# A change to a kernel

A Trainium2 kernel in raw Bass. Each change is traced through the code before it is run; then its result is given, and at the end why.

## The inputs

From the reference program:

~~~python
kernel_name = 'mk_gnn_ffn_d2_gnn_r8_8cd1f0'
~~~

The reference program's inputs, by name, type and shape:

~~~text
x: float32 [6250, 256]
src: int32 [206250]
dst: int32 [206250]
L0_gnn_W: float32 [256, 256]
L0_gnn_a_left: float32 [8, 32]
L0_gnn_a_right: float32 [8, 32]
L0_ffn_W_gat: float32 [256, 16]
L0_ffn_att_src: float32 [4, 4]
L0_ffn_att_dst: float32 [4, 4]
L0_ffn_b_gat: float32 [16]
L0_ffn_ln_gamma: float32 [16]
L0_ffn_ln_beta: float32 [16]
L0_ffn_W1: float32 [4, 256, 512]
L0_ffn_b1: float32 [4, 512]
L0_ffn_W2: float32 [4, 512, 256]
L0_ffn_b2: float32 [4, 256]
L0_ffn_edge_index: int32 [2, 131072]
L1_gnn_weight: float32 [4, 256, 64]
L1_gnn_att_src: float32 [1, 4, 64]
L1_gnn_att_dst: float32 [1, 4, 64]
L1_gnn_bias: float32 [256]
L1_ffn_router_w: float32 [8, 256]
L1_ffn_w1: float32 [8, 682, 256]
L1_ffn_w2: float32 [8, 256, 682]
L1_ffn_w3: float32 [8, 682, 256]
~~~

## The kernel

This version passes the check below. Parts that the changes do not touch are left out, as marked.

~~~python
from contextlib import ExitStack
import concourse.bass as bass
from concourse import mybir
ALU = mybir.AluOpType
ACT = mybir.ActivationFunctionType
AX = mybir.AxisListType
F32 = mybir.dt.float32
I32 = mybir.dt.int32
ds = bass.ds
P = 128
N = 6250
D = 256
NT = 49
NR = NT * P
NTP = 50
NP = NTP * P
# ... lines 17 to 35 left out
    def __init__(self, name, E, F, RS):
        self.name, self.E, self.F, self.RS = name, E, F, RS
        self.RING, self.RU = RS // SLOTS, RS // UNIT
        self.total = P * F
        self.rows = self.total // ROW + 2
        self.max_slots = E + E // P + NT * (CH + 2 * UNIT) + 3 * RS
class Scope:
    def __init__(self, nc, tag, keep=None):
        self.nc, self.tag, self.st, self.sems = nc, tag, ExitStack(), []
        self.keep = keep or self.st
    def __enter__(self):
        return self
    def __exit__(self, *a):
        if self.sems and a[0] is None:
            for x in self.sems:
                self.nc.gpsimd.sem_clear(x)
            self.nc.all_engine_barrier()
        return self.st.__exit__(*a)
    def sb(self, name, shape, dt=F32):
        return self.st.enter_context(self.nc.sbuf_tensor(f"{self.tag}_{name}", shape, dt))
    def ps(self, name, shape, dt=F32):
        return self.st.enter_context(self.nc.psum_tensor(f"{self.tag}_{name}", shape, dt))
    def sem(self, name):
        self.sems.append(self.st.enter_context(self.nc.semaphore(f"{self.tag}_{name}")))
        return self.sems[-1]
    def pool_sem(self, name):
        return self.keep.enter_context(self.nc.semaphore(f"{self.tag}_{name}"))
class Count:
    def __init__(self, sem, base=0):
        self.sem, self.base, self.n = sem, base, 0
    def inc(self, ins, by=1):
        ins.then_inc(self.sem, by)
        self.n += by
        return ins
    def wait(self, eng):
        eng.wait_ge(self.sem, self.base + self.n)
    def link(self, eng, ins):
        self.inc(ins)
        self.wait(eng)
# ... lines 75 to 92 left out
        self.bufs, self.turned, self.sign, self.ident = bufs, turned, sign, ident
        self.cmp_done, self.in_psum, self.copied = cmp_done, turned_in_psum, copied
        self.at = []
# ... lines 96 to 177 left out
class ListSort:
    def __init__(self, cfg, key, payload, clamp, words, firsts, copies):
        self.cfg, self.key, self.payload, self.clamp = cfg, key, payload, clamp
        self.words, self.firsts, self.copies = words, firsts, copies
    def allocate(self, s, S, turned=None):
# ... lines 183 to 187 left out
        self.ids_ready, self.stored, self.ids_stored = s.sem("ids_ready"), s.sem("stored"), s.sem("ids_stored")
# ... lines 189 to 191 left out
    def load(self, eng):
        F, E = self.cfg.F, self.cfg.E
        full, rest = E // F, E % F
# ... lines 195 to 200 left out
    def store(self, nc, eng):
        F = self.cfg.F
# ... lines 203 to 236 left out
            def _(sp):
                ls.load(sp)
                ls.store(nc, sp)
                ls.wait_words(sp)
            @block.vector
            def _(dve):
                ls.clear(dve)
                ls.pack(dve)
                ls.so.vector(dve)
                ls.separate(dve)
            @block.tensor
            def _(pe):
                ls.so.tensor(pe)
            @block.scalar
            def _(act):
                ls.so.scalar(act)
# ... lines 253 to 255 left out
def rank_nodes(nc, ls, starts, inv, info, ell, S, after=None, done=0, storing=False, beside=None, zero=None):
# ... lines 257 to 259 left out
    U, NG = 7, NT // 7
# ... lines 261 to 264 left out
    with Scope(nc, f"rank{cfg.name}", S["keep"]) as s:
# ... lines 266 to 295 left out
        ridx, win, slots = s.sb("ridx", [P, 1], I32), s.sb("win", [P, ROW], I32), s.sb("slots", [P, WIN], I32)
        wshift, wpick = s.sb("wshift", [P, WIN + 8]), [s.sb(f"wpick{i}", [P, WIN + 8]) for i in range(2)]
        empty = s.sb("empty", [P, 2 * cfg.RS], I32)
        made, loaded, searched, qready = s.sem("made"), s.sem("loaded"), s.sem("searched"), s.sem("qready")
        got_row = [s.pool_sem(f"got_row{i}") for i in range(2)]
        counted, startd, st_stored, near_made = s.sem("counted"), s.sem("startd"), s.sem("st_stored"), s.sem("near_made")
# ... lines 302 to 306 left out
        info_done, info_stored, sp_passed, act_passed, self_stored = s.sem("info_done"), s.sem("info_stored"), s.sem("sp_passed"), s.sem("act_passed"), s.sem("self_stored")
        win_step, win_ready, win_full, win_stored, pool_passed, empty_done, stage_stored = [s.sem(n) for n in
            ("win_step", "win_ready", "win_full", "win_stored", "pool_passed", "empty_done", "stage_stored")]
# ... lines 310 to 325 left out
        with nc.Block() as block:
            @block.sync
            def _(sp):
# ... lines 329 to 353 left out
                with sp.Fori(0, left) as i:
# ... lines 355 to 362 left out
                    with sp.Fori(0, n) as w:
                        sp.wait_ge(win_full, w0 + w + 1)
                        sp.sem_inc(sp_passed, 1)
                        sp.dma_start(ell[:, ds(nc.s_assert_within(c0 + (w * WIN + 1), 0, cfg.max_slots - WIN, skip_runtime_bounds_check_because="a window's slots lie within the list's"), WIN)],
                                     slots[:, :]).then_inc(win_stored, 16)
                        sp.wait_ge(win_stored, (w0 + w + 1) * 16)
                        sp.sem_inc(sp_passed, 1)
                last = sp.value_load(inf[0:1, I_C0 + NT:I_C0 + NT + 1], min_val=1, max_val=cfg.max_slots - 2 * cfg.RS)
                sp.wait_ge(made, 5)
                sp.dma_start(ell[:, ds(last, 2 * cfg.RS)], empty[:, :]).then_inc(empty_done, 16)
                sp.wait_ge(empty_done, 16)
                if beside:
                    beside.last_sync(sp)
# ... lines 376 to 381 stand in the diff
                          allow_small_or_imprecise_dtypes=True).then_inc(made, 1)
                pool.memset(empty[:, :], DUMMY).then_inc(made, 1)
                pool.memset(stage[:, :], DUMMY).then_inc(made, 1)
                rows = words.rearrange("(r c) -> r c", c=COARSE)
                if beside:
                    beside.gpsimd(pool, 0)
                pool.wait_ge(qready, 1)
                for i in range(2 * NSEARCH):
                    if i >= 2:
                        pool.wait_ge(counted, (i - 1) * HALF)
                    for v in range(HALF):
                        t = i * HALF + v
                        pool.indirect_dma_start(out=row[i % 2][:, v * COARSE:(v + 1) * COARSE], out_offset=None, in_=rows,
                                                in_offset=bass.IndirectOffsetOnAxis(ap=qi[:, t:t + 1], axis=0)).then_inc(got_row[i % 2], 16)
                if beside:
                    beside.gpsimd(pool, 1)
                def starts_of(g):
                    for t in range(g * U, g * U + U):
                        pool.indirect_dma_start(out=start_g[:, t:t + 1], out_offset=None, in_=starts.rearrange("(n a) -> n a", a=1),
                                                in_offset=bass.IndirectOffsetOnAxis(ap=node_i[:, R0 + t:R0 + t + 1], axis=0)).then_inc(got_start[g % 2], 16)
                def windows_of(g):
# ... lines 403 to 405 left out
                    for u in range(U):
                        pool.indirect_dma_start(out=wide[g % 2][:, u * ROW:(u + 1) * ROW], out_offset=None, in_=copies.rearrange("c (r w) -> (c r) w", w=ROW),
                                                in_offset=bass.IndirectOffsetOnAxis(ap=widx[:, g * U + u:g * U + u + 1], axis=0)).then_inc(got_wide[g % 2], 16)
                def ranks_of(g):
                    for t in range(g * U, g * U + U):
                        pool.indirect_dma_start(out=inv.rearrange("(n a) -> n a", a=1), in_=rank_i[:, t:t + 1], in_offset=None,
                                                out_offset=bass.IndirectOffsetOnAxis(ap=node_i[:, R0 + t:R0 + t + 1], axis=0)).then_inc(inv_set, 16)
# ... lines 413 to 440 left out
            def _(dve):
# ... lines 442 to 554 left out
                def take(g):
# ... lines 556 to 560 left out
                    for k, (by, n) in enumerate(((4, 66), (2, 64), (1, 63))):
# ... lines 562 to 564 left out
                        ins = dve.tensor_tensor(dst[:, :, 0:n], src[:, :, 0:n], shift[:, :, 0:n], ALU.add)
# ... lines 566 to 679 left out
    S = {"ident": outer.sb("ident", [P, P]), "sign": outer.sb("sign", [P, 8]), "keep": outer.st}
# ... lines 681 to 683 left out
        made, step = s.sem("made"), s.sem("step")
        with nc.Block() as block:
            @block.gpsimd
            def _(pool):
                pool.memset(S["ident"][:, :], 0.0).then_inc(made, 1)
                pool.iota(pi[:, :], [[0, 1]], base=0, channel_multiplier=1).then_inc(made, 1)
                pool.wait_ge(made, 2)
                pool.affine_select(out=S["ident"][:, :], in_=S["ident"][:, :], compare_op=ALU.not_equal, fill=1.0, base=0,
                                   pattern=[[-1, P]], channel_multiplier=1).then_inc(made, 1)
            @block.vector
            def _(dve):
                dve.wait_ge(made, 3)
                st = Count(step)
                st.link(dve, dve.tensor_scalar(sh[:, :], pi[:, :], 1, None, ALU.logical_shift_left))
                st.link(dve, dve.tensor_tensor(sh[:, :], sh[:, :], pi[:, :], ALU.bitwise_xor))
                for r in range(8):
                    st.inc(dve.tensor_scalar(g[:, r:r + 1], sh[:, :], r, 1, ALU.logical_shift_right, ALU.bitwise_and))
                st.wait(dve)
                st.link(dve, dve.tensor_copy(gf[:, :], g[:, :]))
                st.link(dve, dve.tensor_scalar(S["sign"][:, :], gf[:, :], -2.0, 1.0, ALU.mult, ALU.add))
    return S
class Stream:
    def __init__(self, nc, s, cfg, RW, table, ell, info):
        self.nc, self.cfg, self.RW, self.table, self.ell, self.info = nc, cfg, RW, table, ell, info
        self.inf = s.sb("info", [1, INFO], I32)
        self.idx = [s.sb(f"idx{i}", [P, SLOTS], I32) for i in range(cfg.RING)]
        self.ring = s.sb("ring", [P, cfg.RS * RW])
        self.info_in, self.start_pool, self.ready, self.taken = s.sem("info_in"), s.sem("start_pool"), s.sem("ready"), s.sem("taken")
        self.idx_in = [s.sem(f"idx_in{i}") for i in range(cfg.RING)]
        self.got = [s.pool_sem(f"got{i}") for i in range(cfg.RING)]
        self.sp_passed, self.dve_passed, self.act_passed = s.sem("sp_passed"), s.sem("dve_passed"), s.sem("act_passed")
# ... lines 715 to 760 left out
    def __init__(self, parts=()):
        self.parts = parts
        self.cuts = []
        for ls, lo, hi, first, last in parts:
            n = last - first
            self.cuts.append([lo + (hi - lo) * i // n for i in range(n + 1)])
# ... lines 767 to 817 left out
        st = Stream(nc, s, cfg, RW, table, ell, info)
# ... lines 819 to 824 left out
        const, tstep, added, cstep, tail = s.sem("const"), s.sem("tstep"), s.sem("added"), s.sem("cstep"), s.sem("tail")
        scored, probs, blank, used = s.sem("scored"), s.sem("probs"), s.sem("blank"), s.sem("used")
# ... lines 827 to 831 left out
            def _(sp):
                st.sync(sp)
            @block.gpsimd
            def _(pool):
                st.gpsimd(pool)
# ... lines 837 to 978 left out
        st = Stream(nc, s, cfg, RW, table, ell, info)
# ... lines 980 to 982 left out
        weighted, summed = s.sb("weighted", [P, SJ * CW]), s.sb("summed", [P, CW])
# ... lines 984 to 991 left out
            def _(sp):
                st.sync(sp)
            @block.gpsimd
            def _(pool):
                st.gpsimd(pool)
# ... lines 997 to 1080 left out
            def _(pe):
                pe.wait_ge(ffn.weights_in, ffn.nweights * 16)
                with pe.Fori(0, NTP // 2) as b:
                    ffn.tensor(pe, b)
# ... lines 1085 to 1120 left out
    EX, HID, TB = 4, 512, 2
    def __init__(self, xt, w1, b1, w2, b2, y, S):
        self.xt_d, self.w1_d, self.b1_d, self.w2_d, self.b2_d, self.y_d, self.S = xt, w1, b1, w2, b2, y, S
    def allocate(self, nc, s):
        EX, HID = self.EX, self.HID
        self.nc = nc
        self.xt = s.sb("xt", [P, 2 * 2 * P])
        self.w1 = s.sb("w1", [P, EX * 2 * HID])
        self.w2 = s.sb("w2", [P, EX * 4 * D])
        self.b1, self.b2 = s.sb("b1", [P, EX * 4]), s.sb("b2", [P, EX * D])
        self.ht = s.sb("ht", [P, EX * 4 * 2 * P])
        self.ysb = s.sb("ysb", [P, 2 * EX * D])
        self.hp, self.yp = s.ps("hp", [P, self.TB * 4 * P]), s.ps("yp", [P, 2 * EX * D])
        self.weights_in, self.xt_in, self.h_made, self.gelu = s.sem("weights_in"), s.sem("xt_in"), s.sem("h_made"), s.sem("gelu")
        self.y_made, self.y_copied, self.y_stored, self.xt_used = [s.sem(n) for n in ("y_made", "y_copied", "y_stored", "xt_used")]
# ... lines 1136 to 1167 left out
        W = self.EX * D
# ... lines 1169 to 1173 left out
        HID = self.HID
# ... lines 1175 to 1203 left out
U = 5
ROUNDS = NTP // U
HT = NTP // 2
def choose(dve, st, score, E, tri, work, prob):
    gt, eq, rank, keep, mx = work
# ... lines 1209 to 1220 left out
    def __init__(self, nc, k, H, C, x_in, x_out, table, weights, agg=None, inv=None, extra=None):
        self.nc, self.k, self.H, self.C, self.W = nc, k, H, C, H * C + 2 * H if k < 3 else EX
        self.x_in, self.x_out, self.table, self.weights, self.agg, self.inv, self.extra = x_in, x_out, table, weights, agg, inv, extra
        self.steps = ROUNDS + 2
    def allocate(self, s, S):
        k, W = self.k, self.W
        self.ident = S["ident"]
        self.x = [s.sb(f"x{i}", [P, U * D]) for i in range(self.XB)]
        self.xn, self.xt = [s.sb(f"xn{i}", [P, U * D]) for i in range(2)], [s.sb(f"xt{i}", [P, U * D]) for i in range(2)]
# ... lines 1230 to 1244 left out
        self.st = Count(self.step)
# ... lines 1246 to 1278 left out
        k, wc3, weights, w_in = self.k, self.wc3, self.weights, self.w_in
# ... lines 1280 to 1353 left out
        k, H, C, wc3, st = self.k, self.H, self.C, self.wc3, self.st
# ... lines 1355 to 1365 left out
        for kc in range(2 if k < 3 else 0):
# ... lines 1367 to 1371 left out
        st = self.st
# ... lines 1373 to 1376 left out
        keep = self.keep[:, :, :]
# ... lines 1378 to 1405 left out
        st, z, keep = self.st, self.z, self.keep[:, :, :]
# ... lines 1407 to 1414 left out
        st.inc(dve.tensor_copy(self.extra["rank"][:, a:b, :], self.rank[:, :, :]))
# ... lines 1416 to 1423 left out
        st.link(dve, dve.tensor_tensor(self.extra["gate"][:, a:b, :], prob, all_columns(z), ALU.mult))
# ... lines 1425 to 1429 left out
        k, st = self.k, self.st
# ... lines 1431 to 1472 left out
        k, W = self.k, self.W
# ... lines 1474 to 1513 left out
        k, W = self.k, self.W
# ... lines 1515 to 1548 left out
            def _(sp):
                dn.first_sync(sp)
                for j in range(dn.steps):
                    dn.sync(sp, j)
                dn.last_sync(sp)
            @block.gpsimd
            def _(pool):
                dn.gpsimd(pool, 0)
                dn.gpsimd(pool, 1)
            @block.vector
            def _(dve):
                dn.first_vector(dve)
                for j in range(dn.steps):
                    dn.vector(dve, j)
                    if j == HT // U + 2:
                        dn.gate(dve, 0)
                dn.gate(dve, 1)
            @block.tensor
            def _(pe):
                for j in range(dn.steps):
                    dn.tensor(pe, j)
            @block.scalar
            def _(act):
                for j in range(dn.steps):
                    dn.scalar(act, j)
                    if j == HT // U + 2:
                        dn.gate_scalar(act, 0)
                dn.gate_scalar(act, 1)
def prepare(nc, x, x0, tables, zeroed, S):
    with Scope(nc, "prep") as s:
# ... lines 1579 to 1581 left out
        cleared, filled, stored, step = s.sem("cleared"), s.sem("filled"), s.sem("stored"), s.sem("step")
        rest = N - (NT - 1) * P
        n = 0
        with nc.Block() as block:
            @block.vector
            def _(dve):
                dve.memset(z[:, :], 0.0).then_inc(cleared, 1)
                st = Count(step)
                for e, (t, H) in zip(empty, tables):
                    RW = t.shape[1]
                    st.link(dve, dve.memset(e[:, :], 0.0))
                    st.link(dve, dve.memset(e[:, RW - 2 * H:RW - H], NEG))
                dve.sem_inc(filled, 1)
            @block.sync
            def _(sp):
# ... lines 1597 to 1607 left out
                sp.wait_ge(filled, 1)
                for e, (t, H) in zip(empty, tables):
                    st.inc(sp.dma_start(t[DUMMY:DUMMY + 1, :], e[:, :]), 16)
                st.wait(sp)
EX = 8
HID = 682
HJ = 6
# ... lines 1615 to 1637 stand in the diff
        self.w1, self.w2, self.w3, self.w13t, self.w2t, self.ident = w1, w2, w3, w13t, w2t, ident
        self.parts = 3 * EX
        self.segs = [(0, 1)] + [(1 + i * 4, 4) for i in range((NT - 1) // 4)]
# ... lines 1641 to 1671 left out
    def turn(self, pe, p):
        e, q = p // 3, p % 3
        piece = [P] * (HJ - 1) + [HR]
# ... lines 1675 to 1677 left out
        if q < 2:
            for kc in range(2):
                for j, m in enumerate(piece):
                    at = kc * self.KC + j * P
                    mm = pe.transpose(self.ps[:, at:at + m], self.n13[q][0:m, j * D + kc * P:j * D + (kc + 1) * P], self.ident[0:m, 0:m])
        else:
            for j, m in enumerate(piece):
                for c in range(2):
                    mm = pe.transpose(self.ps[0:m, j * D + c * P:j * D + (c + 1) * P], self.n2[:, c * HID + j * P:c * HID + j * P + m], self.ident[:, :])
        mm.then_inc(self.turned, 1)
    def keep(self, act, p):
# ... lines 1689 to 1698 left out
        else:
# ... lines 1700 to 1704 left out
            act.dma_start(self.w2t[e, :, 0:5 * D], self.t2[:, 0:5 * D]).then_inc(self.t2_stored, 16)
            act.dma_start(self.w2t[e, 0:HR, 5 * D:6 * D], self.t2[0:HR, 5 * D:6 * D]).then_inc(self.t2_stored, 16)
        if e + 1 < EX:
            self.load(act, e + 1, q)
    def end_scalar(self, act):
# ... lines 1710 to 1716 stand in the diff
        real, fake, below, ones = s.sb("real", [P, NTP]), s.sb("fake", [P, NTP]), s.sb("below", [P, P]), s.sb("ones", [P, P])
        sel, run, per = s.sb("sel", [P, EX, NTP]), s.sb("run", [P, EX, NTP]), s.sb("per", [P, EX])
        sums = s.ps("sums", [P, 2 * EX])
        tiles_i, tiles, ends, base = s.sb("tiles_i", [P, EX], I32), s.sb("tiles", [P, EX]), s.sb("ends", [P, EX]), s.sb("base", [P, EX])
# ... lines 1721 to 1730 stand in the diff
            def _(act):
                w13, w2, w_in = R["w13"], R["w2"], R["w_in"]
                for e in range(EX):
                    act.dma_start(w13[:, e * W13:(e + 1) * W13], w13t[e, :, :]).then_inc(w_in, 16)
                    act.dma_start(w2[:, e * W2:e * W2 + 5 * D], w2t[e, :, 0:5 * D]).then_inc(w_in, 16)
                    act.dma_start(w2[0:HR, e * W2 + 5 * D:(e + 1) * W2], w2t[e, 0:HR, 5 * D:6 * D]).then_inc(w_in, 16)
                act.wait_ge(w_in, EX * 48)
            @block.gpsimd
            def _(pool):
                pool.iota(node[:, :], [[P, NTP]], base=0, channel_multiplier=1).then_inc(made, 1)
                for c in range(2):
# ... lines 1742 to 1763 stand in the diff
                pe.matmul(sums[:, 0:EX], below[:, :], per[:, :], start=True, stop=True)
                pe.matmul(sums[:, EX:2 * EX], ones[:, :], per[:, :], start=True, stop=True).then_inc(summed, 1)
            @block.vector
            def _(dve):
                st = Count(step)
                dve.wait_ge(made, 5)
                rk = R["rank"]
                st.inc(dve.memset(ones[:, :], 1.0))
                st.inc(dve.memset(one8[:, :], 1.0))
                st.inc(dve.tensor_scalar(below[:, :], pq[:, :], 0.5, None, ALU.is_gt))
                st.inc(dve.tensor_scalar(real[:, :], node[:, :], float(N), None, ALU.is_lt))
                st.inc(dve.tensor_scalar(fake[:, :], node[:, :], float(N), None, ALU.is_ge))
                st.inc(dve.tensor_copy(tau[:, :], tau_i[:, :]))
                st.link(dve, dve.tensor_scalar(prod[:, :, :], rk[:, :, :], 1.5, None, ALU.is_lt))
                st.link(dve, dve.tensor_tensor(sel[:, :, :].rearrange("p e t -> p t e"), prod[:, :, :], real[:, :].unsqueeze(2).to_broadcast([P, NTP, EX]), ALU.mult))
# ... lines 1779 to 1782 left out
                dve.sem_inc(counted, 1)
                dve.wait_ge(summed, 1)
# ... lines 1785 to 1788 left out
                st.link(dve, dve.tensor_tensor(base[:, :], ends[:, :], tiles[:, :], ALU.subtract))
                st.link(dve, dve.tensor_scalar(base[:, :], base[:, :], float(P), -1.0, ALU.mult, ALU.add))
# ... lines 1791 to 1847 stand in the diff
                    for kc in range(2):
                        for c in range(4):
# ... lines 1850 to 1949 stand in the diff
    lists = [
        (Cfg("0", 206250, 2048, 96), a["dst"], a["src"], None, 8, 32),
        (Cfg("1", 131072, 1024, 96), a["L0_ffn_edge_index"][1], a["L0_ffn_edge_index"][0], N - 1, 4, 4),
        (Cfg("2", 206250, 2048, 96), a["src"], a["dst"], None, 4, 64),
    ]
    x0, x1, x2, x3 = [dram(nc, f"x{i}", (NP, D)) for i in range(4)]
    xt1 = dram(nc, "xt1", (NTP, P, 2 * P))
    y1 = dram(nc, "y1", (NP, 4 * D))
    tabs, outs, invs, infos, ells, starts = [], [], [], [], [], []
    for i, (cfg, key, payload, clamp, H, C) in enumerate(lists):
        RW = H * C + 2 * H
# ... lines 1961 to 1966 left out
    with Scope(nc, "all") as outer:
        S = constants(nc, outer)
        prepare(nc, a["x"], x0, [(tabs[i], lists[i][4]) for i in range(3)], [o[NR:NP, :] for o in outs], S)
        sorts = [ListSort(cfg, key, payload, clamp, dram(nc, f"words{i}", (cfg.total,)), dram(nc, f"firsts{i}", (cfg.total // COARSE,)),
# ... lines 1971 to 1977 stand in the diff
        dense = [
            DenseBeside(nc, 0, 8, 32, x0, None, tabs[0],
# ... lines 1980 to 1983 left out
            DenseBeside(nc, 2, 4, 64, x1, x2, tabs[2],
                        {"w": a["L1_gnn_weight"], "neigh": a["L1_gnn_att_dst"].rearrange("a h c -> a (h c)"), "mine": a["L1_gnn_att_src"].rearrange("a h c -> a (h c)"),
                         "gamma": a["L0_ffn_ln_gamma"], "beta": a["L0_ffn_ln_beta"], "b_gat": a["L0_ffn_b_gat"]},
                        agg=outs[1], inv=invs[1], extra={"y": y1}),
        ]
# ... lines 1989 to 1995 stand in the diff
                sorts[1].allocate(soon, S)
                share = Beside([(sorts[1], 0, len(sorts[1].so.steps), 0, 17), (sorts[2], 0, EARLY, 17, len(SEGS))])
                aggregate(nc, lists[0][0], 8, 32, tabs[0], infos[0], ells[0], outs[0], True, S, share, SEGS)
            rank(1, after=sorts[2], done=EARLY, beside=dense[1])
        ffn = SmallExperts(xt1, a["L0_ffn_W1"], a["L0_ffn_b1"], a["L0_ffn_W2"], a["L0_ffn_b2"], y1, S)
        aggregate_small(nc, lists[1][0], 4, 4, tabs[1], infos[1], ells[1], outs[1], S, ffn)
        rank(2, beside=dense[2])
# ... lines 2003 to 2016 stand in the diff
def kernel(**inputs):
    import numpy as np
# ... lines 2019 to 2031 left out
~~~

## The check

Each version is built for the chip and then run in the instruction-level simulator with its race detector on. The run must end, and the outputs must be finite and agree with the reference within bounds. A version can fail by a data race, a semaphore race, a deadlock, NaN or inf, wrong values, a read of memory that it has not written, or a refusal by the build. The simulator fills memory that was never written with NaN and refuses most reads of bytes that still belong to an earlier tile.

## Change 1, to the kernel above

~~~diff
--- before.py
+++ after.py
@@ -376,6 +376,8 @@
             @block.gpsimd
             def _(pool):
                 pool.iota(thr_i, [[P, NTP]], base=0, channel_multiplier=1).then_inc(made, 1)
+                if zero:
+                    zero.gpsimd(pool)
                 pool.iota(vrow_i[:, :], [[1, P]], base=0, channel_multiplier=P).then_inc(made, 1)
                 pool.iota(rank_i[:, :], [[P, NTP]], base=0, channel_multiplier=1).then_inc(made, 1)
                 pool.iota(iota_w[:, :], [[1, SW - 1]], base=0, channel_multiplier=0,
@@ -1615,23 +1617,26 @@
 HR = HID - 5 * P
 MT = (2 * N + EX * (P - 1)) // P
 SPARE = MT * P
-SLOT_ROWS = SPARE + 4 * P
-class ExpertRowsZero:
-    def __init__(self, xe, ye):
-        self.xe, self.ye = xe, ye
+LT = MT + 4
+class EmptySlots:
+    def __init__(self, slots):
+        self.slots = slots
     def allocate(self, s):
-        self.z = s.sb("z", [P, 7 * D])
-        self.zeroed, self.zeros_stored = s.sem("zeroed"), s.sem("zeros_stored")
+        self.entry, self.dest = s.sb("entry", [P, LT, 4], I32), s.sb("dest", [P, LT], I32)
+        self.made, self.filled, self.slots_stored = s.sem("dest_made"), s.sem("filled"), s.sem("slots_stored")
+    def gpsimd(self, pool):
+        pool.iota(self.dest[:, :], [[0, LT]], base=2 * NP, channel_multiplier=1).then_inc(self.made, 1)
     def vector(self, dve):
-        dve.memset(self.z[:, :], 0.0).then_inc(self.zeroed, 1)
+        fl = Count(self.filled)
+        fl.link(dve, dve.memset(self.entry[:, :, :], NP - 1))
+        fl.inc(dve.memset(self.entry[:, :, 2], 0))
+        dve.wait_ge(self.made, 1)
+        fl.inc(dve.tensor_copy(self.entry[:, :, 1], self.dest[:, :]))
     def scalar(self, act):
-        act.wait_ge(self.zeroed, 1)
-        with act.Fori(0, MT // 7) as i:
-            act.dma_start(self.xe[ds(i * (7 * P), 7 * P), :].rearrange("(p a) d -> p (a d)", p=P), self.z[:, :]).then_inc(self.zeros_stored, 16)
-        for rows in (self.xe, self.ye):
-            act.dma_start(rows[SPARE:SLOT_ROWS, :].rearrange("(p a) d -> p (a d)", p=P), self.z[:, 0:4 * D]).then_inc(self.zeros_stored, 16)
+        act.wait_ge(self.filled, 3)
+        act.dma_start(self.slots.rearrange("(p t) w -> p (t w)", t=LT), self.entry[:, :, :].rearrange("p t w -> p (t w)")).then_inc(self.slots_stored, 16)
     def end_scalar(self, act):
-        act.wait_ge(self.zeros_stored, (MT // 7 + 2) * 16)
+        act.wait_ge(self.slots_stored, 16)
 class WeightTurns:
     KC = 6 * P
     def __init__(self, w1, w2, w3, w13t, w2t, ident):
@@ -1710,7 +1715,7 @@
         act.wait_ge(self.t13_stored, EX * 16)
         act.wait_ge(self.t2_stored, EX * 32)
 W13, W2 = 4 * HID, HJ * D
-def dispatch(nc, xn3, xe, w13t, w2t, R, S):
+def dispatch(nc, slots, w13t, w2t, R, S):
     with Scope(nc, "dispatch", S["keep"]) as s:
         node, spare, tau_i = s.sb("node", [P, NTP], I32), s.sb("spare", [P, 2, NTP], I32), s.sb("tau_i", [1, MT + 1], I32)
         pq = s.sb("pq", [P, P], I32)
@@ -1721,10 +1726,10 @@
         one8 = s.sb("one8", [P, EX])
         is_k, prod, posf = s.sb("is_k", [P, NTP, EX]), s.sb("prod", [P, NTP, EX]), s.sb("posf", [P, NTP])
         cmp, tef, tau = s.sb("cmp", [1, MT + 1, EX]), s.sb("tef", [1, MT + 1]), s.sb("tau", [1, MT + 1])
-        pos5 = s.sb("pos5", [P, 2, U], I32)
-        rows = s.sb("rows", [P, 2 * U * D])
-        made, step, counted, summed, ready, loaded, used, sp_passed, pool_passed, set5 = [s.sem(n) for n in
-            ("made", "step", "counted", "summed", "ready", "loaded", "used", "sp_passed", "pool_passed", "set5")]
+        pos_i, lane, where = s.sb("pos_i", [P, NTP], I32), s.sb("lane", [P, NTP], I32), s.sb("where", [P, 2, NTP], I32)
+        entry = s.sb("entry", [P, 2, NTP, 4], I32)
+        gates = entry[:, :, :, :].bitcast(F32)
+        made, step, counted, summed, placed = [s.sem(n) for n in ("made", "step", "counted", "summed", "placed")]
         scattered = s.pool_sem("scattered")
         with nc.Block() as block:
             @block.scalar
@@ -1742,22 +1747,12 @@
                     pool.iota(spare[:, c, :], [[2 * P, NTP]], base=SPARE - 2 * P * (NT - 1) + c * P, channel_multiplier=1).then_inc(made, 1)
                 pool.iota(tau_i[:, :], [[1, MT + 1]], base=0, channel_multiplier=0).then_inc(made, 1)
                 pool.iota(pq[:, :], [[1, P]], base=0, channel_multiplier=-1).then_inc(made, 1)
-                with pool.Fori(0, ROUNDS) as i:
-                    pool.wait_ge(set5, i * 2 + 2)
-                    pool.wait_ge(loaded, i * 16 + 16)
-                    pool.sem_inc(pool_passed, 1)
-                    for u in range(U):
-                        for c in range(2):
-                            pool.indirect_dma_start(out=xe, in_=rows[:, u * D:(u + 1) * D], in_offset=None,
-                                                    out_offset=bass.IndirectOffsetOnAxis(ap=pos5[:, c, u:u + 1], axis=0)).then_inc(scattered, 16)
-                pool.wait_ge(scattered, ROUNDS * 2 * U * 16)
-            @block.sync
-            def _(sp):
-                with sp.Fori(0, ROUNDS) as i:
-                    sp.wait_ge(scattered, i * (2 * U * 16))
-                    sp.sem_inc(sp_passed, 1)
-                    sp.dma_start(rows[:, 0:U * D].rearrange("p (u d) -> p u d", u=U), xn3[ds(i * (U * P), U * P), :].rearrange("(u p) d -> p u d", p=P)).then_inc(loaded, 16)
-                sp.wait_ge(loaded, ROUNDS * 16)
+                for c in range(2):
+                    pool.wait_ge(placed, c + 1)
+                    for t in range(NTP):
+                        pool.indirect_dma_start(out=slots, in_=entry[:, c, t, :], in_offset=None,
+                                                out_offset=bass.IndirectOffsetOnAxis(ap=where[:, c, t:t + 1], axis=0)).then_inc(scattered, 16)
+                pool.wait_ge(scattered, 2 * NTP * 16)
             @block.tensor
             def _(pe):
                 pe.wait_ge(counted, 1)
@@ -1791,57 +1786,71 @@
                 st.link(dve, dve.tensor_tensor(base[:, :], base[:, :], sums[:, 0:EX], ALU.add))
                 st.link(dve, dve.tensor_tensor(run[:, :, :], run[:, :, :], base[:, :].unsqueeze(2).to_broadcast([P, EX, NTP]), ALU.add))
                 for c in range(2):
+                    st.inc(dve.tensor_copy(entry[:, c, :, 0], node[:, :]))
+                    st.inc(dve.tensor_scalar(entry[:, c, :, 1], node[:, :], float(c * NP), None, ALU.add))
                     st.link(dve, dve.tensor_scalar(is_k[:, :, :], rk[:, :, :], float(c), None, ALU.is_equal))
                     st.link(dve, dve.tensor_tensor(prod[:, :, :], run[:, :, :].rearrange("p e t -> p t e"), is_k[:, :, :], ALU.mult))
                     st.link(dve, dve.tensor_reduce(posf[:, :], prod[:, :, :], AX.X, ALU.add))
                     st.link(dve, dve.tensor_tensor(posf[:, :], posf[:, :], real[:, :], ALU.mult))
                     st.link(dve, dve.tensor_tensor(prod[:, :, 0], spare[:, c, :], fake[:, :], ALU.mult))
-                    st.link(dve, dve.tensor_tensor(R["pos"][:, c, :], posf[:, :], prod[:, :, 0], ALU.add))
+                    st.link(dve, dve.tensor_tensor(pos_i[:, :], posf[:, :], prod[:, :, 0], ALU.add))
+                    st.inc(dve.tensor_scalar(lane[:, :], pos_i[:, :], P - 1, None, ALU.bitwise_and))
+                    st.link(dve, dve.tensor_scalar(pos_i[:, :], pos_i[:, :], 7, None, ALU.logical_shift_right))
+                    st.inc(dve.scalar_tensor_tensor(out=where[:, c, :], in0=lane[:, :], scalar=float(LT), in1=pos_i[:, :], op0=ALU.mult, op1=ALU.add))
                     st.link(dve, dve.tensor_tensor(prod[:, :, :], R["gate"][:, :, :], is_k[:, :, :], ALU.mult))
-                    st.link(dve, dve.tensor_reduce(R["g"][:, c, :], prod[:, :, :], AX.X, ALU.add))
+                    st.link(dve, dve.tensor_reduce(gates[:, c, :, 2], prod[:, :, :], AX.X, ALU.add))
+                    dve.sem_inc(placed, 1)
                 st.link(dve, dve.tensor_tensor(cmp[:, :, :], tau[:, :].unsqueeze(2).to_broadcast([1, MT + 1, EX]),
                                                ends[0:1, :].unsqueeze(1).to_broadcast([1, MT + 1, EX]), ALU.is_ge))
                 st.link(dve, dve.tensor_reduce(tef[:, :], cmp[:, :, :], AX.X, ALU.add))
                 st.link(dve, dve.tensor_scalar(R["expert"][:, :], tef[:, :], float(EX - 1), None, ALU.min))
-                with dve.Fori(0, ROUNDS) as i:
-                    dve.wait_ge(scattered, i * (2 * U * 16))
-                    dve.tensor_copy(pos5[:, 0, :], R["pos"][:, 0, ds(i * U, U)]).then_inc(set5, 1)
-                    dve.tensor_copy(pos5[:, 1, :], R["pos"][:, 1, ds(i * U, U)]).then_inc(set5, 1)
-def experts(nc, xe, ye, R, S):
+def experts(nc, xn, slots, yc, R, S):
     HC = HID // 2
+    B = 3
     with Scope(nc, "experts", S["keep"]) as s:
         w13, w2 = R["w13"], R["w2"]
-        x, xt = s.sb("x", [P, D]), s.sb("xt", [P, D])
-        sg, h, ht, ysb = s.sb("sg", [P, HID]), s.sb("h", [P, HID]), s.sb("ht", [P, HJ * P]), s.sb("ysb", [P, D])
+        lst = s.sb("list", [P, LT * 4], I32)
+        gate = lst[:, :].bitcast(F32)
+        x, ysb = [s.sb(f"x{b}", [P, D]) for b in range(B)], [s.sb(f"ysb{b}", [P, D]) for b in range(B)]
+        xt, sg, h, ht = s.sb("xt", [P, D]), s.sb("sg", [P, HID]), s.sb("h", [P, HID]), s.sb("ht", [P, HJ * P])
         xp, hp, htp, yp = s.ps("xp", [P, 512]), s.ps("hp", [P, 4 * 512]), s.ps("htp", [P, 2 * 512]), s.ps("yp", [P, 512])
-        x_in, x_turned, xt_made, hidden, silu, h_made, h_turned, ht_made, y_made, y_copied, stored, sp_passed = [s.sem(n) for n in
-            ("x_in", "x_turned", "xt_made", "hidden", "silu", "h_made", "h_turned", "ht_made", "y_made", "y_copied", "stored", "sp_passed")]
+        list_in, x_turned, xt_made, hidden, silu, h_made, h_turned, ht_made, y_made, y_copied = [s.sem(n) for n in
+            ("list_in", "x_turned", "xt_made", "hidden", "silu", "h_made", "h_turned", "ht_made", "y_made", "y_copied")]
+        x_in, scattered = [s.pool_sem(f"x_in{b}") for b in range(B)], [s.pool_sem(f"y_scattered{b}") for b in range(B)]
         hp3 = hp[:, :].rearrange("p (c n) -> p c n", c=4)
         piece = [P] * (HJ - 1) + [HR]
         with nc.Block() as block:
             @block.sync
             def _(sp):
-                sp.dma_start(x[:, :], xe[0:P, :]).then_inc(x_in, 16)
-                sp.wait_ge(x_turned, 1)
-                sp.dma_start(x[:, :], xe[P:2 * P, :]).then_inc(x_in, 16)
-                with sp.Fori(0, MT - 1) as t:
-                    sp.wait_ge(x_turned, t + 2)
-                    sp.sem_inc(sp_passed, 1)
-                    sp.dma_start(x[:, :], xe[ds((t + 2) * P, P), :]).then_inc(x_in, 16)
-                    sp.wait_ge(y_copied, t + 1)
-                    sp.sem_inc(sp_passed, 1)
-                    sp.dma_start(ye[ds(t * P, P), :], ysb[:, :]).then_inc(stored, 16)
-                sp.wait_ge(y_copied, MT)
-                sp.dma_start(ye[(MT - 1) * P:MT * P, :], ysb[:, :]).then_inc(stored, 16)
-                sp.wait_ge(stored, MT * 16)
-                sp.wait_ge(x_in, (MT + 1) * 16)
+                sp.dma_start(lst[:, :], slots.rearrange("(p t) w -> p (t w)", t=LT)).then_inc(list_in, 16)
+                sp.wait_ge(list_in, 16)
+            @block.gpsimd
+            def _(pool):
+                for b in range(B):
+                    pool.sem_inc(scattered[b], 16)
+                pool.wait_ge(list_in, 16)
+                def scatter(t):
+                    pool.wait_ge(y_copied, t + 1)
+                    pool.indirect_dma_start(out=yc, in_=ysb[t % B][:, :], in_offset=None,
+                                            out_offset=bass.IndirectOffsetOnAxis(ap=lst[:, t * 4 + 1:t * 4 + 2], axis=0)).then_inc(scattered[t % B], 16)
+                for t in range(MT + 1):
+                    if t >= B:
+                        pool.wait_ge(x_turned, t - B + 1)
+                    pool.indirect_dma_start(out=x[t % B][:, :], out_offset=None, in_=xn,
+                                            in_offset=bass.IndirectOffsetOnAxis(ap=lst[:, t * 4:t * 4 + 1], axis=0)).then_inc(x_in[t % B], 16)
+                    if t >= B:
+                        scatter(t - B)
+                for t in range(MT + 1 - B, MT):
+                    scatter(t)
+                for b in range(B):
+                    pool.wait_ge(scattered[b], (MT // B + 1) * 16)
             @block.tensor
             def _(pe):
-                def turn_x(t):
-                    pe.wait_ge(x_in, t * 16 + 16)
+                def turn_x(t, b, n):
+                    pe.wait_ge(x_in[b], n * 16)
                     pe.wait_ge(xt_made, t)
                     for kc in range(2):
-                        mm = pe.transpose(xp[:, kc * P:(kc + 1) * P], x[:, kc * P:(kc + 1) * P], S["ident"][:, :])
+                        mm = pe.transpose(xp[:, kc * P:(kc + 1) * P], x[b][:, kc * P:(kc + 1) * P], S["ident"][:, :])
                     mm.then_inc(x_turned, 1)
                 def up(t, at):
                     pe.wait_ge(xt_made, t + 1)
@@ -1850,100 +1859,91 @@
                             rhs = w13[:, ds(at * W13 + (kc * 2 * HID + c * HC), HC)]
                             mm = pe.matmul(hp3[:, c, 0:HC], xt[:, kc * P:(kc + 1) * P], rhs, start=(kc == 0), stop=(kc == 1))
                     mm.then_inc(hidden, 1)
-                turn_x(0)
+                turn_x(0, 0, 1)
                 first = pe.value_load(R["expert"][0:1, 0:1], min_val=0, max_val=EX - 1)
                 up(0, first)
-                with pe.Fori(0, MT) as t:
-                    e = pe.value_load(R["expert"][0:1, ds(t, 1)], min_val=0, max_val=EX - 1)
-                    nxt = pe.value_load(R["expert"][0:1, ds(t + 1, 1)], min_val=0, max_val=EX - 1)
-                    turn_x(t + 1)
-                    pe.wait_ge(h_made, t + 1)
-                    pe.wait_ge(ht_made, t * 2)
-                    for j, m in enumerate(piece):
-                        mm = pe.transpose(htp[0:m, j * P:(j + 1) * P], h[:, j * P:j * P + m], S["ident"][:, :])
-                    mm.then_inc(h_turned, 1)
-                    up(t + 1, nxt)
-                    pe.wait_ge(ht_made, t * 2 + 2)
-                    pe.wait_ge(y_copied, t)
-                    for j, m in enumerate(piece):
-                        mm = pe.matmul(yp[:, 0:D], ht[0:m, j * P:(j + 1) * P], w2[0:m, ds(e * W2 + j * D, D)], start=(j == 0), stop=(j == HJ - 1))
-                    mm.then_inc(y_made, 1)
+                with pe.Fori(0, MT // B) as i:
+                    for b in range(B):
+                        t = i * B + b
+                        e = pe.value_load(R["expert"][0:1, ds(t, 1)], min_val=0, max_val=EX - 1)
+                        nxt = pe.value_load(R["expert"][0:1, ds(t + 1, 1)], min_val=0, max_val=EX - 1)
+                        turn_x(t + 1, (b + 1) % B, i + (2 if b == B - 1 else 1))
+                        pe.wait_ge(h_made, t + 1)
+                        pe.wait_ge(ht_made, t * 2)
+                        for j, m in enumerate(piece):
+                            mm = pe.transpose(htp[0:m, j * P:(j + 1) * P], h[:, j * P:j * P + m], S["ident"][:, :])
+                        mm.then_inc(h_turned, 1)
+                        up(t + 1, nxt)
+                        pe.wait_ge(ht_made, t * 2 + 2)
+                        pe.wait_ge(y_copied, t)
+                        for j, m in enumerate(piece):
+                            mm = pe.matmul(yp[:, 0:D], ht[0:m, j * P:(j + 1) * P], w2[0:m, ds(e * W2 + j * D, D)], start=(j == 0), stop=(j == HJ - 1))
+                        mm.then_inc(y_made, 1)
             @block.scalar
             def _(act):
                 def copy_x(t):
                     act.wait_ge(x_turned, t + 1)
                     act.wait_ge(hidden, t)
                     act.activation(xt[:, :], xp[:, 0:D], ACT.Copy).then_inc(xt_made, 1)
-                copy_x(0)
-                with act.Fori(0, MT) as t:
+                def gated(t):
                     act.wait_ge(hidden, t + 1)
                     act.activation(sg[:, :].rearrange("p (c n) -> p c n", c=2), hp3[:, 0:2, 0:HC], ACT.Silu).then_inc(silu, 1)
+                copy_x(0)
+                gated(0)
+                with act.Fori(0, MT) as t:
                     copy_x(t + 1)
                     act.wait_ge(y_made, t)
                     act.wait_ge(h_turned, t + 1)
                     act.activation(ht[:, 0:5 * P], htp[:, 0:5 * P], ACT.Copy).then_inc(ht_made, 1)
                     act.activation(ht[0:HR, 5 * P:], htp[0:HR, 5 * P:6 * P], ACT.Copy).then_inc(ht_made, 1)
+                    gated(t + 1)
             @block.vector
             def _(dve):
-                with dve.Fori(0, MT) as t:
+                def multiply(t):
                     dve.wait_ge(silu, t + 1)
                     dve.wait_ge(h_turned, t)
                     dve.tensor_tensor(h[:, :].rearrange("p (c n) -> p c n", c=2), sg[:, :].rearrange("p (c n) -> p c n", c=2),
                                       hp3[:, 2:4, 0:HC], ALU.mult).then_inc(h_made, 1)
-                    dve.wait_ge(y_made, t + 1)
-                    dve.wait_ge(stored, t * 16)
-                    dve.tensor_copy(ysb[:, :], yp[:, 0:D]).then_inc(y_copied, 1)
-def combine(nc, x3, ye, out, R, S):
-    with Scope(nc, "combine", S["keep"]) as s:
-        pos5 = s.sb("pos5", [P, 2, U], I32)
-        x, y = s.sb("x", [P, U * D]), s.sb("y", [P, 2 * U * D])
-        set5, x_in, step, done, stored, sp_passed, pool_passed = [s.sem(n) for n in ("set5", "x_in", "step", "done", "stored", "sp_passed", "pool_passed")]
-        got = s.pool_sem("got")
-        x3v = x[:, :].rearrange("p (u d) -> p u d", u=U)
-        whole = ROUNDS - 1
+                dve.wait_ge(list_in, 16)
+                multiply(0)
+                with dve.Fori(0, MT // B) as i:
+                    for b in range(B):
+                        t = i * B + b
+                        multiply(t + 1)
+                        dve.wait_ge(y_made, t + 1)
+                        dve.wait_ge(scattered[b], i * 16 + 16)
+                        dve.tensor_scalar(ysb[b][:, :], yp[:, 0:D], gate[:, ds(t * 4 + 2, 1)], None, ALU.mult).then_inc(y_copied, 1)
+def finish(nc, x3, yc, out, S):
+    A, Q = 50, 5
+    L = N // A
+    W = A // Q * D
+    with Scope(nc, "finish", S["keep"]) as s:
+        x, y0, y1 = [s.sb(n, [L, A * D]) for n in ("x", "y0", "y1")]
+        came, added, done, stored = [s.sem(f"came{q}") for q in range(Q)], s.sem("added"), s.sem("done"), s.sem("stored")
+        def rows(t):
+            return t.rearrange("(p a) d -> p (a d)", p=L)
         with nc.Block() as block:
+            @block.scalar
+            def _(act):
+                for q in range(Q):
+                    act.dma_start(y0[:, q * W:(q + 1) * W], rows(yc[0:N, :])[:, q * W:(q + 1) * W]).then_inc(came[q], 16)
+                    act.dma_start(y1[:, q * W:(q + 1) * W], rows(yc[NP:NP + N, :])[:, q * W:(q + 1) * W]).then_inc(came[q], 16)
             @block.sync
             def _(sp):
-                with sp.Fori(0, whole) as i:
-                    sp.wait_ge(stored, i * 16)
-                    sp.sem_inc(sp_passed, 1)
-                    sp.dma_start(x3v, x3[ds(i * (U * P), U * P), :].rearrange("(u p) d -> p u d", p=P)).then_inc(x_in, 16)
-                    sp.wait_ge(done, i + 1)
-                    sp.sem_inc(sp_passed, 1)
-                    sp.dma_start(out[ds(i * (U * P), U * P), :].rearrange("(u p) d -> p u d", p=P), x3v).then_inc(stored, 16)
-                sp.wait_ge(stored, whole * 16)
-                sp.dma_start(x3v, x3[whole * U * P:NP, :].rearrange("(u p) d -> p u d", p=P)).then_inc(x_in, 16)
-                sp.wait_ge(done, ROUNDS)
-                full = NT - 1 - whole * U
-                r0 = whole * U * P
-                sp.dma_start(out[r0:r0 + full * P, :].rearrange("(u p) d -> p u d", p=P), x3v[:, 0:full, :]).then_inc(stored, 16)
-                sp.dma_start(out[(NT - 1) * P:N, :], x[0:N - (NT - 1) * P, full * D:(full + 1) * D]).then_inc(stored, 16)
-                sp.wait_ge(stored, (whole + 2) * 16)
-            @block.gpsimd
-            def _(pool):
-                with pool.Fori(0, ROUNDS) as i:
-                    pool.wait_ge(set5, i * 2 + 2)
-                    pool.sem_inc(pool_passed, 1)
-                    for c in range(2):
-                        for u in range(U):
-                            at = (c * U + u) * D
-                            pool.indirect_dma_start(out=y[:, at:at + D], out_offset=None, in_=ye,
-                                                    in_offset=bass.IndirectOffsetOnAxis(ap=pos5[:, c, u:u + 1], axis=0)).then_inc(got, 16)
+                for q in range(Q):
+                    sp.dma_start(x[:, q * W:(q + 1) * W], rows(x3[0:N, :])[:, q * W:(q + 1) * W]).then_inc(came[q], 16)
+                for q in range(Q):
+                    sp.wait_ge(done, q + 1)
+                    sp.dma_start(rows(out)[:, q * W:(q + 1) * W], x[:, q * W:(q + 1) * W]).then_inc(stored, 16)
+                sp.wait_ge(stored, Q * 16)
             @block.vector
             def _(dve):
-                with dve.Fori(0, ROUNDS) as i:
-                    dve.wait_ge(step, i * (2 * U))
-                    dve.tensor_copy(pos5[:, 0, :], R["pos"][:, 0, ds(i * U, U)]).then_inc(set5, 1)
-                    dve.tensor_copy(pos5[:, 1, :], R["pos"][:, 1, ds(i * U, U)]).then_inc(set5, 1)
-                    dve.wait_ge(x_in, i * 16 + 16)
-                    dve.wait_ge(got, i * (2 * U * 16) + 2 * U * 16)
-                    for c in range(2):
-                        for u in range(U):
-                            at = (c * U + u) * D
-                            dve.scalar_tensor_tensor(out=x3v[:, u, :], in0=y[:, at:at + D], scalar=R["g"][:, c, ds(i * U + u, 1)], in1=x3v[:, u, :],
-                                                     op0=ALU.mult, op1=ALU.add).then_inc(step, 1)
-                        dve.wait_ge(step, i * (2 * U) + (c + 1) * U)
-                    dve.sem_inc(done, 1)
+                for q in range(Q):
+                    a, b = q * W, (q + 1) * W
+                    dve.wait_ge(came[q], 48)
+                    dve.tensor_tensor(y0[:, a:b], y0[:, a:b], y1[:, a:b], ALU.add).then_inc(added, 1)
+                    dve.wait_ge(added, q + 1)
+                    dve.tensor_tensor(x[:, a:b], x[:, a:b], y0[:, a:b], ALU.add).then_inc(done, 1)
 def dram(nc, name, shape, dt=F32):
     return nc.dram_tensor(name, shape, dt, kind="Internal").ap()
 def build(nc, a, out):
@@ -1971,7 +1971,7 @@
                           dram(nc, f"copies{i}", (COPIES, cfg.rows * ROW), I32))
                  for i, (cfg, key, payload, clamp, H, C) in enumerate(lists)]
         w13t, w2t = dram(nc, "w13t", (EX, P, 4 * HID)), dram(nc, "w2t", (EX, P, HJ * D))
-        xe, ye = dram(nc, "xe", (SLOT_ROWS, D)), dram(nc, "ye", (SLOT_ROWS, D))
+        slots, yc = dram(nc, "slots", (P * LT, 4), I32), dram(nc, "yc", (2 * NP + P, D))
         def rank(i, **more):
             ls = sorts[i]
             rank_nodes(nc, ls, starts[i], invs[i], infos[i], ells[i], S, **more)
@@ -1989,7 +1989,7 @@
         with Scope(nc, "first_sort", S["keep"]) as first:
             sorts[0].allocate(first, S)
             sort_first(nc, sorts[0], S)
-            rank(0, storing=True, beside=dense[0], zero=ExpertRowsZero(xe, ye))
+            rank(0, storing=True, beside=dense[0], zero=EmptySlots(slots))
         with Scope(nc, "last_sort", S["keep"]) as later:
             sorts[2].allocate(later, S)
             with Scope(nc, "next_sort", S["keep"]) as soon:
@@ -2003,14 +2003,14 @@
         turns = WeightTurns(a["L1_ffn_w1"], a["L1_ffn_w2"], a["L1_ffn_w3"], w13t, w2t, S["ident"])
         aggregate(nc, lists[2][0], 4, 64, tabs[2], infos[2], ells[2], outs[2], False, S, turns, turns.segs)
         xn3 = dram(nc, "xn3", (NP, D))
-        R = {"rank": outer.sb("rank", [P, NTP, EX]), "gate": outer.sb("gate", [P, NTP, EX]), "pos": outer.sb("pos", [P, 2, NTP], I32),
-             "g": outer.sb("g", [P, 2, NTP]), "expert": outer.sb("expert", [1, MT + 1], I32)}
+        R = {"rank": outer.sb("rank", [P, NTP, EX]), "gate": outer.sb("gate", [P, NTP, EX]), "expert": outer.sb("expert", [1, MT + 1], I32)}
         dense_last(nc, DenseBeside(nc, 3, 0, 0, x2, x3, None, {"w": a["L1_ffn_router_w"], "bias": a["L1_gnn_bias"]},
                                    agg=outs[2], inv=invs[2], extra={"xn": xn3, "rank": R["rank"], "gate": R["gate"]}), S)
-        R.update(w13=outer.sb("w13", [P, EX * W13]), w2=outer.sb("w2", [P, EX * W2]), w_in=outer.sem("w_in"))
-        dispatch(nc, xn3, xe, w13t, w2t, R, S)
-        experts(nc, xe, ye, R, S)
-        combine(nc, x3, ye, out, R, S)
+        with Scope(nc, "mixture", S["keep"]) as mix:
+            R.update(w13=mix.sb("w13", [P, EX * W13]), w2=mix.sb("w2", [P, EX * W2]), w_in=mix.sem("w_in"))
+            dispatch(nc, slots, w13t, w2t, R, S)
+            experts(nc, xn3, slots, yc, R, S)
+        finish(nc, x3, yc, out, S)
 _ORDER = ["x", "src", "dst", "L0_gnn_W", "L0_gnn_a_left", "L0_gnn_a_right", "L0_ffn_W_gat", "L0_ffn_att_src", "L0_ffn_att_dst",
           "L0_ffn_b_gat", "L0_ffn_ln_gamma", "L0_ffn_ln_beta", "L0_ffn_W1", "L0_ffn_b1", "L0_ffn_W2", "L0_ffn_b2", "L0_ffn_edge_index",
           "L1_gnn_weight", "L1_gnn_att_src", "L1_gnn_att_dst", "L1_gnn_bias", "L1_ffn_router_w", "L1_ffn_w1", "L1_ffn_w2", "L1_ffn_w3"]
~~~

### Trace

1. The hunks, in order.
 - Rank pool block: adds `zero.gpsimd(pool)` after the first iota.
 - `ExpertRowsZero` becomes `EmptySlots`: buffers `entry` [P,109,4] I32 and `dest` [P,109]; semaphores `dest_made`, `filled`, `slots_stored`; DRAM `slots`.
 - `dispatch` signature and buffers: drops `pos5` and `rows`; adds `pos_i`, `lane`, `where`, `entry`, its F32 view `gates`, and `placed`.
 - Dispatch pool and sync: the row copy goes; 100 scatters of 16-byte entries into `slots` replace it.
 - Dispatch vector: fills `entry` and `where`; the final Fori goes.
 - `experts`: loads `lst`, gathers from `xn`, keeps three `x` and `ysb` buffers, scatters to `yc`; the Tensor and Vector loops unroll by 3, and Silu moves one tile ahead.
 - `combine` becomes `finish`, with 125-partition tiles.
 - Build: `slots` and `yc` replace `xe` and `ye`; `w13`, `w2` and `w_in` move into scope `mix`.

2. Constants. MT = (12500 + 1016)//128 = 105, LT = 109, SPARE = 13440. `slots` has 128*109 = 13952 rows and `yc` has 12928. MT//B = 35 exactly, so no tile is lost in the unrolled loops.

3. `EmptySlots`. `fl.link` fills all four words with 6399 and waits. Word 2 is then zeroed, and word 1 is copied from `dest` after `dest_made` reaches 1. The writes total 3 increments, matching `act.wait_ge(self.filled, 3)`. `dest` is 12800+p, the last 128 rows of `yc`. The pool iota has no new wait before it, so the Vector wait is met. `end_scalar` waits 16 for the one DMA. The new buffers take 2180 bytes where `z` took 7168.

4. Positions. The spare at t=48, c=0 is 13440+p, and at t=49, c=1 it is 13824+p, at most 13951. `lane` is pos & 127 and the shifted `pos_i` is pos >> 7, so `where` = lane*109 + tile, at most 127*109+108 = 13951. That is in bounds and matches `"(p t) w -> p (t w)", t=LT`. All values are below 2^24, so fp32 internal arithmetic is exact. Does the in-place shift of `pos_i` race with the `lane` read just before it? Both are Vector instructions, with no wait between them. The hazard is write-after-read with identical start and shape. The next `st.link` waits both out before `where` reads them.

5. `placed`. Every write to `entry[:, c]` and `where[:, c]` goes through `st.inc` or `st.link`, and the last link precedes `dve.sem_inc(placed, 1)`. Pool waits for c+1. The pass for c=1 writes the other half, so pending DMAs of c=0 are not overwritten. Pool ends on 2*50*16 = 1600. Slot positions are unique per (node, choice), so these scatters do not overlap.

6. Who writes word 3 of the dispatch `entry`? Words 0, 1 and 2 are written; no changed line writes word 3, and unchanged lines cannot, since the name is new. The scatter `in_=entry[:, c, t, :]` moves all four words, so 4 stale or unfilled bytes per entry pass into `slots` and then `lst`. Readers of `lst` use `t * 4`, `t * 4 + 1` and `t * 4 + 2` only, so no value depends on word 3. The operand is I32 and is only copied; a NaN pattern there never enters float arithmetic. It is a real risk if the check refuses the copy itself; it cannot change an output.

7. `experts`, gathers. Trips t=0..2 go to x[0..2]. At t=3 Pool waits x_turned ≥ 1, gathers into x[0], then scatters tile 0. At t=105 it waits 103, gathers into x[0], then scatters 102; the tail scatters 103 and 104. On the Tensor side, trip i=0, b=2 calls `turn_x(3, 0, 2)`, the second fill of x[0]; i=17, b=0 calls `turn_x(52, 1, 18)`, and tile 52 = 3*17+1 is fill 18; the last is `turn_x(105, 0, 36)`. Fill counts are 36, 35, 35, so the waits agree. Each `x_in[b]` has one DMA in flight, since the refill waits for the turn that consumed the previous fill.

8. `scattered[b]`. The initial 16 opens the first `dve.wait_ge(scattered[b], i * 16 + 16)`. Tile t's scatter waits y_copied ≥ t+1, after that Vector wait, so a later increment cannot stand in for an earlier one. The total is 16 + 35*16 = 576 = (35+1)*16. These are pool semaphores with fresh names and are not cleared.

9. Is there a cycle from moving Silu and `multiply` ahead? Trip 0: h_made 1 lets Tensor set h_turned 1; `copy_x(1)` gives xt_made 2; `up(1)` gives hidden 2; Scalar's two `ht` copies meet `y_made` ≥ 0, and Tensor makes y 1. `gated(1)` and `multiply(1)` follow, then the y copy. Trip 1 needs h_made 2 and y_copied 1, both already reachable. At t=104, `up(105)` makes hidden 106, `gated(105)` silu 106 and `multiply(105)` h_made 106. `expert` has 106 entries. No cycle appears.

10. Buffers there. `hp` is rewritten by `up(t+1)` only after h_made t+1, behind both Silu and multiply. `sg` is rewritten after hidden t+2, itself behind h_made t+1. `h` waits h_turned, `ht` waits y_made, `yp` waits y_copied. No bank is accessed by two engines without a wait between them.

11. Duplicate destinations. Empty slots of every tile name row 12800+p. The total of 97.66 full tiles plus rounding leaves several padded tail tiles, so successive scatters can write the same dummy rows unordered; the Trainium skill on DMA says two DMAs on one engine are not ordered. `finish` reads `yc[0:N]` and `yc[NP:NP+N]` only, ending at row 12649, so the bytes do not matter. Whether the detector resolves indirect rows is not shown; this stays a risk.

12. `yc` coverage. Each node below 6250 has one slot per choice in tiles below 105, so every row `finish` reads is written. The padding gather of `xn` row 6399 is in bounds; the removed sync block read the same row, `xn3` up to 6400 rows.

13. `finish`. 125*50 = 6250, W = 2560 and 5*2560 = 12800. Three tiles take 153600 bytes after `mix` closes. Each `came[q]` collects three DMAs, and 48 is their full count. The first add is waited by `added` q+1 before the second reads `y0`. The output DMA waits `done` q+1.

14. Operands. `gate[:, ds(t * 4 + 2, 1)]` is an F32 [P,1] scalar, legal on Vector, and list_in was waited. `gates` is an F32 reduction output, so no low-precision accumulation arises.

15. Weighing. Counts, indices and buffers agree. The riskiest new access is `in_=entry[:, c, t, :]` with its unwritten fourth word, closed by the `lst` indices that never name that word; next is the overlap in the dummy rows. Neither reaches an output, so the forecast is a narrow pass.

Verdict before the run: it passes the check (chance of passing: 52 in 100).

### Result

The version read memory that it had not written, or went out of bounds.

~~~text
RuntimeError: Attempt to read data for sbuf tensor dispatch_entry (id: 451) accessed memory that's potentially conflicting with
  - rank2_y1 (line 55, 
~~~

## Trying a fix

Step 6 named it: word 3 of dispatch's `entry`. The message's `dispatch_entry` is that tile; `rank2_y1`, before the cut, is the earlier tensor whose bytes it still holds. The 100 scatters of `entry[:, c, t, :]` read those bytes, so the copy itself is refused.

~~~diff
--- before.py
+++ after.py
@@ -1788,4 +1788,5 @@
                 for c in range(2):
                     st.inc(dve.tensor_copy(entry[:, c, :, 0], node[:, :]))
+                    st.inc(dve.memset(entry[:, c, :, 3], 0))
                     st.inc(dve.tensor_scalar(entry[:, c, :, 1], node[:, :], float(c * NP), None, ALU.add))
                     st.link(dve, dve.tensor_scalar(is_k[:, :, :], rk[:, :, :], float(c), None, ALU.is_equal))
~~~

The memset gives each half its fourth word, and the next `st.link` waits for it before `placed` rises, so every scatter reads four written words. The bytes are disjoint from the other three words, and `Count` absorbs the extra increment with no space added. What remains is what this stop hid: unordered scatters onto dummy rows 12800+p of `yc`, and the unrun `experts` and `finish`. A pass is likelier than not. Chance of passing: 77 in 100.

The patched version stopped with an error in the simulator.

~~~text
RuntimeError: Attempt to update semaphore #151 experts_y_scattered0 in software dma but it must start at 0 and instead its value is 16
~~~

### A second try, on top of the first

The first fault is gone: the simulator is past dispatch's scatters, and another fault that it hid now shows. The message says that `experts_y_scattered0` holds 16 where a software DMA needs it to start at 0. In `experts`, Pool runs `pool.sem_inc(scattered[b], 16)` for all three `b`, so the first scatter of tile 0 finds 16 there. The change added that credit to open Vector's first wait, `i * 16 + 16`. Without it, trip `i` has to wait for the `i` earlier scatters from `ysb[b]`, that is `i * 16`, and Pool's end count is 35*16 = 560. No other printed pool semaphore is given a credit. The overlap of step 11 is removed too: `dest` gets its own row per tile and lane, 12800 + t*128 + p, and `yc` grows to hold them.

~~~diff
--- before.py
+++ after.py
@@ -1626,5 +1626,5 @@
         self.made, self.filled, self.slots_stored = s.sem("dest_made"), s.sem("filled"), s.sem("slots_stored")
     def gpsimd(self, pool):
-        pool.iota(self.dest[:, :], [[0, LT]], base=2 * NP, channel_multiplier=1).then_inc(self.made, 1)
+        pool.iota(self.dest[:, :], [[P, LT]], base=2 * NP, channel_multiplier=1).then_inc(self.made, 1)
     def vector(self, dve):
         fl = Count(self.filled)
@@ -1828,6 +1828,4 @@
             @block.gpsimd
             def _(pool):
-                for b in range(B):
-                    pool.sem_inc(scattered[b], 16)
                 pool.wait_ge(list_in, 16)
                 def scatter(t):
@@ -1845,5 +1843,5 @@
                     scatter(t)
                 for b in range(B):
-                    pool.wait_ge(scattered[b], (MT // B + 1) * 16)
+                    pool.wait_ge(scattered[b], MT // B * 16)
             @block.tensor
             def _(pe):
@@ -1913,5 +1911,5 @@
                         multiply(t + 1)
                         dve.wait_ge(y_made, t + 1)
-                        dve.wait_ge(scattered[b], i * 16 + 16)
+                        dve.wait_ge(scattered[b], i * 16)
                         dve.tensor_scalar(ysb[b][:, :], yp[:, 0:D], gate[:, ds(t * 4 + 2, 1)], None, ALU.mult).then_inc(y_copied, 1)
 def finish(nc, x3, yc, out, S):
@@ -1973,5 +1971,5 @@
                  for i, (cfg, key, payload, clamp, H, C) in enumerate(lists)]
         w13t, w2t = dram(nc, "w13t", (EX, P, 4 * HID)), dram(nc, "w2t", (EX, P, HJ * D))
-        slots, yc = dram(nc, "slots", (P * LT, 4), I32), dram(nc, "yc", (2 * NP + P, D))
+        slots, yc = dram(nc, "slots", (P * LT, 4), I32), dram(nc, "yc", (2 * NP + LT * P, D))
         def rank(i, **more):
             ls = sorts[i]
~~~

Each `scattered[b]` now starts at 0 and only its scatters raise it; Vector's first wait is for 0, later ones count exactly the earlier scatters from that buffer, and no cycle arises because tile t's scatter needs only `y_copied`. The largest `dest` is 12800 + 13951, inside the enlarged `yc`, and exact in fp32. SBUF use is unchanged. The rest of `experts` and all of `finish` have not yet run, which is the main doubt. Chance of passing: 77 in 100.

The patched version passed the check.

The run confirms that the first stop was word 3 and that both stops are gone; it was not run on a chip. With the credit gone, each of Vector's waits still covers the same earlier scatters. The `dest` hunk was not tested alone, so it is not proven necessary. "needs only `y_copied`" is false: Pool first issues a later gather, after its `x_turned` wait; still no cycle.

## Why change 1 failed

The check's text decides the first stop: it refuses most reads of bytes that still belong to an earlier tile, whatever later uses them, and the scatter's read is among these. Before the change the scatters read only the columns of `rows` that a waited DMA had filled. By the code, a chip would copy word 3 unharmed, since `experts` takes only the other three words (not run); there the memset would change no output.

The second stop has its own rule. The Trainium skill's page on DMA says that a DMA's semaphore must be 0 at its first DMA use; Pool's `sem_inc` broke that before the first scatter. Before the change, `stored` began without a credit and Vector waited for `t * 16`, which lets the first trip through at 0.

The trace in hindsight. Step 6 found the place and left one condition open: whether the check refuses the copy itself. The check's own sentence answers it. With it, step 6's comparison of the words the scatter reads with the three written columns would have settled the first stop before the run. Step 15 is a false step: it closed the access with the indices of a later consumer, as if only bytes that reach an output counted.

Step 8 went wrong as well. Its sums agree, but it took the initial 16 as a harmless way to open the first wait and did not ask whether a semaphore that a DMA raises may start above 0. The credit was not needed, because a wait for `i * 16` is already met in trip 0.

Step 11's suspicion, the dummy row 12800+p shared by every tile, was left open. Neither message reports it. The patched version does not have it: `[[P, LT]]` spreads `dest` over 12800 to 26751, and `yc` grows to 26752 rows. Whether the shared rows would have been stopped is not run.

To carry over. When a change packs fields into a record and a DMA moves the whole record, compare the words written with the words the DMA reads. Under this check an unwritten padding word fails at the DMA's read itself, even if no later instruction uses it. Start a software DMA's semaphore at 0, and open a first wait by its count instead of by a credit.
